# A change to a kernel

A Trainium2 kernel in Tile for eight cores. Each change is traced through the code before it is run; then its result is given, and at the end why.

## The inputs

From the reference program:

~~~python
kernel_name = 'mk_prb_d1_jaxref_r4_57c1df'
_drawn_inputs = setup_float32
def setup_float32(seed: int=0):
    np.random.seed(seed)
    _w = jnp.asarray
    def _L0_attn_setup():
        import jax, jax.numpy as jnp
        import numpy as np
        HEADS = 16
        DIM_HEAD = 64
        B, T, C = (4, 512, 256)
        def apply_rope(x):
            d = x.shape[-1]
            seq_len = x.shape[1]
            inv_freq = 1.0 / 10000.0 ** (jnp.arange(0, d, 2, dtype=jnp.float32) / d)
            pos = jnp.arange(seq_len, dtype=jnp.float32)
            ang = pos[:, None] * inv_freq[None, :]
            sin = jnp.sin(ang)[None]
            cos = jnp.cos(ang)[None]
            x1, x2 = (x[..., 0::2], x[..., 1::2])
            rot = jnp.stack([x1 * cos - x2 * sin, x1 * sin + x2 * cos], axis=-1)
            return rot.reshape(x.shape)
        key = jax.random.key(0)
        ks = jax.random.split(key, 6)
        inner = HEADS * DIM_HEAD
        w = 0.02
        return {'x': jax.random.normal(ks[0], (B, T, C), dtype=jnp.float32), 'Wq': jax.random.normal(ks[1], (C, inner), dtype=jnp.float32) * w, 'Wk': jax.random.normal(ks[2], (C, inner), dtype=jnp.float32) * w, 'Wv': jax.random.normal(ks[3], (C, inner), dtype=jnp.float32) * w, 'Wo': jax.random.normal(ks[4], (inner, C), dtype=jnp.float32) * w, 'bo': jnp.zeros((C,), dtype=jnp.float32)}
    _L0_attn_in = _L0_attn_setup()
    def _L0_ffn_setup():
        import jax, jax.numpy as jnp
        import numpy as np
        B, S, D, E, H, K = (64, 512, 256, 32, 1024, 8)
        key = jax.random.key(0)
        k0, k1, k2, k3 = jax.random.split(key, 4)
        x = jax.random.normal(k0, (B, S, D), jnp.float32)
        gate_w = jax.random.normal(k1, (E, D), jnp.float32) * (1.0 / np.sqrt(D))
        gate_b = jnp.zeros((E,), jnp.float32)
        w1 = jax.random.normal(k2, (E, D + 1, H), jnp.float32) * (1.0 / np.sqrt(D + 1))
        w2 = jax.random.normal(k3, (E, H + 1, D), jnp.float32) * (1.0 / np.sqrt(H + 1))
        return {'x': x, 'gate_w': gate_w, 'gate_b': gate_b, 'w1': w1, 'w2': w2}
    _L0_ffn_in = _L0_ffn_setup()
    _d = {'L0_attn_x': _L0_attn_in['x'], 'L0_attn_Wq': _L0_attn_in['Wq'], 'L0_attn_Wk': _L0_attn_in['Wk'], 'L0_attn_Wv': _L0_attn_in['Wv'], 'L0_attn_Wo': _L0_attn_in['Wo'], 'L0_attn_bo': _L0_attn_in['bo'], 'L0_ffn_gate_w': _L0_ffn_in['gate_w'], 'L0_ffn_gate_b': _L0_ffn_in['gate_b'], 'L0_ffn_w1': _L0_ffn_in['w1'], 'L0_ffn_w2': _L0_ffn_in['w2']}
    _x0 = _d['L0_attn_x']
    _d['L0_attn_x'] = jax.random.normal(jax.random.fold_in(jax.random.key(0), 1), (4, 1024, 256), dtype=_x0.dtype)
    del _x0
    return _d
def setup_float32(seed=0):
    import zlib
    import numpy as np
    out = dict(_drawn_inputs(seed))
    spreads = {'L0_attn_bo': (0.0, 0.1), 'L0_ffn_gate_b': (0.0, 0.1)}
    factors = {'L0_attn_Wq': 8.0, 'L0_attn_Wk': 8.0, 'L0_attn_Wv': 3.311, 'L0_attn_Wo': 3.303}
    for name, (base, spread) in spreads.items():
        noise = np.random.default_rng([zlib.crc32(name.encode()), seed]).standard_normal(out[name].shape)
        drawn = base * np.exp(spread * noise) if base else spread * noise
        out[name] = jnp.asarray(drawn.astype(out[name].dtype))
    for name, factor in factors.items():
        out[name] = (out[name] * factor).astype(out[name].dtype)
    return out
def setup_inputs():
    return {k: jnp.asarray(v).astype(jnp.bfloat16) for k, v in setup_float32(0).items()}
~~~

## The kernel

This version passes the check below. Lines that stand in the diff are not repeated here, as marked.

~~~python
# ... lines 1 to 3 stand in the diff
from concourse import mybir
from concourse.libnrt import get_dma_mask_from_physical, PhysicalAddress
from concourse.replica_groups import logical_to_physical_core_id
BF = mybir.dt.bfloat16
F32 = mybir.dt.float32
ALU = mybir.AluOpType
ACTF = mybir.ActivationFunctionType
def input_shard_spec():
    return {
        "L0_attn_x": (("core_a", "core_b"), None, None),
        "L0_attn_Wq": (None, "hbm"),
        "L0_attn_Wk": (None, "hbm"),
        "L0_attn_Wv": (None, "hbm"),
        "L0_attn_Wo": ("hbm", None),
        "L0_ffn_gate_w": ("hbm", None),
        "L0_ffn_gate_b": ("hbm",),
        "L0_ffn_w1": (("hbm", "core_a", "core_b"), None, None),
        "L0_ffn_w2": (("hbm", "core_a", "core_b"), None, None),
    }
def _bf16(a):
    import ml_dtypes
    return np.ascontiguousarray(a.astype(ml_dtypes.bfloat16))
def _tables():
    d = np.arange(128) % 64
    inv = 1.0 / 10000.0 ** ((2.0 * (d // 2)) / 64.0)
    ang = inv.astype(np.float32)[:, None] * np.arange(1024, dtype=np.float32)[None, :]
    sign = np.where(d % 2 == 0, -1.0, 1.0)[:, None]
    return _bf16(np.stack([np.cos(ang), np.sin(ang) * sign], axis=1))
def kernel(tc, ins, outs):
    nc = tc.nc
    x_d = ins["L0_attn_x"]
# ... lines 35 to 43 stand in the diff
        wpool = es.enter_context(tc.tile_pool(name="work", bufs=2))
# ... lines 45 to 58 stand in the diff
        wq = cpool.tile([128, 2, HD], BF, name="wq")
        wk = cpool.tile([128, 2, HD], BF, name="wk")
# ... lines 61 to 179 stand in the diff
                i = 2 * k + i2
                for h in range(2):
                    for j in range(i + 1):
                        o = j * 256 + (128 if (i2 == 1 and j <= 2 * k) else 0)
                        nc.tensor.matmul(pv[:, i2 * 2 + h, :], pt[:, h, o:o + 128], v_sb[:, j, 2 * p + h, :], start=(j == 0), stop=(j == i))
            nc.vector.reciprocal(out=rec[:, p, k, :].unsqueeze(2), in_=pv[:, :, 64:65])
            nc.vector.tensor_tensor(
                out=o_sb[:, 2 * k:2 * k + 2, 128 * p:128 * p + 128].rearrange("p i (h d) -> p i h d", h=2),
# ... lines 188 to 232 stand in the diff
                    nc.tensor.matmul(ps[:, c * 16:(c + 1) * 16], xn[:, t, c * 128:(c + 1) * 128], m_tok[:, t, :], start=(t == 0), stop=(t == NT - 1))
            for hh in range(2):
# ... lines 235 to 255 stand in the diff
            for c in range(2):
                for e in range(4):
                    o = (c * 4 + e) * 4
                    for k in range(8):
                        nc.tensor.matmul(ps[:, o:o + 4], w2[:, e, k, c * 128:(c + 1) * 128], hT[:, (k * 4 + e) * 4:(k * 4 + e) * 4 + 4], start=False, stop=(k == 7), skip_group_check=True)
            for hh in range(2):
# ... lines 262 to 302 stand in the diff
                    dst = logical_to_physical_core_id(base, node)
                    pa = PhysicalAddress.from_phys(dst, node_id=node)
                    cc.remote_dma(allp[:, k, me], part[:, 2 * k:2 * k + 2, :], remote_sem=sems[2 + k], pid=pa.pnc, routing_id=pa.rid,
                                  dma_engine_mask=get_dma_mask_from_physical(arm.pa.phys, dst))
                    if me == 0:
# ... lines 308 to 362 stand in the diff
~~~

## The check

Each version is built for the chip and then run in the instruction-level simulator with its race detector on. The run must end, and the outputs must be finite and agree with the reference within bounds. A version can fail by a data race, a semaphore race, a deadlock, NaN or inf, wrong values, a read of memory that it has not written, or a refusal by the build. The simulator fills memory that was never written with NaN and refuses most reads of bytes that still belong to an earlier tile. Tile gives a tile its slot at its first write; tiles of one tag take their slots in the order in which the code first writes them, while other ready work may be reordered; a deadlock over slots is found when the kernel is built.

## Change 1, to the kernel above

~~~diff
--- before.py
+++ after.py
@@ -1,3 +1,4 @@
+from contextlib import ExitStack
 import numpy as np
 import concourse.bass as bass
 import concourse.tile as tile
@@ -35,9 +36,9 @@
     out_d = outs[0]
     T, C, HD = 1024, 256, 512
     NT = 8
+    E = mybir.EngineType
     tab_d = nc.inline_tensor(_tables(), name="ropetab")
     id_d = nc.inline_tensor(_bf16(np.eye(128)), name="identm")
-    from contextlib import ExitStack
     es = ExitStack()
     with es:
         cpool = es.enter_context(tc.tile_pool(name="const", bufs=1))
@@ -45,14 +46,13 @@
         ptpool = es.enter_context(tc.tile_pool(name="pt", bufs=3))
         ps2 = es.enter_context(tc.tile_pool(name="ps2", bufs=3, space=bass.MemoryType.PSUM))
         ps1 = es.enter_context(tc.tile_pool(name="ps1", bufs=2, space=bass.MemoryType.PSUM))
-        def S2(dt=F32):
+        es.enter_context(tc.manual_schedule())
+        def S2():
             return ps2.tile([128, 2, 512], F32, tag="s", name="s")
         def S1():
             return ps1.tile([128, 512], F32, tag="m", name="m")
         def S1b():
             return ps1.tile([128, 1024], BF, tag="m", name="mb")
-        SP = mybir.EngineType.SP
-        es.enter_context(tc.manual_schedule(engines={SP}))
         x_sb = cpool.tile([128, NT, C], BF, name="x_sb")
         x_v = x_d[:, :, :].rearrange("o (t p) c -> p (o t) c", p=128)
         ident = cpool.tile([128, 128], BF, name="ident")
@@ -61,119 +61,147 @@
         wv = cpool.tile([128, 2, HD], BF, name="wv")
         tab = cpool.tile([128, 2, T], BF, name="tab")
         gw = cpool.tile([16, C], BF, name="gw")
-        gb = cpool.tile([16, 1], BF, name="gb")
-        bo_b = cpool.tile([128, C], BF, name="bo_b")
+        gb = cpool.tile([1, 16], BF, name="gb")
         wo = cpool.tile([128, 4, C], BF, name="wo")
         w1 = cpool.tile([128, 4, 2, 1024], BF, name="w1")
         w1b = cpool.tile([4, 1024], BF, name="w1b")
         w2 = cpool.tile([128, 4, 8, C], BF, name="w2")
         w2b = cpool.tile([4, C], BF, name="w2b")
-        def ldw(w, n):
-            return dict(out=w[:], in_=ins["L0_attn_" + n][:, :].rearrange("(c p) n -> p c n", p=128))
-        nc.sync.dma_start(out=x_sb[:, 0:2, :], in_=x_v[:, 0:2, :])
-        nc.scalar.dma_start(out=ident[:], in_=id_d[:, :])
-        nc.scalar.dma_start(**ldw(wq, "Wq"))
-        nc.sync.dma_start(out=x_sb[:, 2:4, :], in_=x_v[:, 2:4, :])
-        nc.sync.dma_start(**ldw(wk, "Wk"))
-        nc.scalar.dma_start(out=tab[:], in_=tab_d[:, :, :])
-        nc.sync.dma_start(**ldw(wv, "Wv"))
-        nc.sync.dma_start(out=x_sb[:, 4:8, :], in_=x_v[:, 4:8, :])
-        def load_late(g):
-            if g == 0:
-                nc.sync.dma_start(out=gw[:], in_=ins["L0_ffn_gate_w"][:, :])
-                nc.sync.dma_start(out=gb[:], in_=ins["L0_ffn_gate_b"][:].unsqueeze(1))
-                nc.sync.dma_start(out=bo_b[:], in_=ins["L0_attn_bo"][:].partition_broadcast(128))
-                nc.sync.dma_start(out=w1b[:], in_=ins["L0_ffn_w1"][:, 256, :])
-                nc.sync.dma_start(out=w2b[:], in_=ins["L0_ffn_w2"][:, 1024, :])
-            if g == 1:
-                nc.sync.dma_start(out=wo[:], in_=ins["L0_attn_Wo"][:, :].rearrange("(k p) n -> p k n", p=128))
-            for e in (2 * (g % 2), 2 * (g % 2) + 1):
-                if g < 2:
-                    nc.sync.dma_start(out=w1[:, e], in_=ins["L0_ffn_w1"][e, 0:256, :].rearrange("(c p) h -> p c h", p=128))
-                else:
-                    nc.sync.dma_start(out=w2[:, e], in_=ins["L0_ffn_w2"][e, 0:1024, :].rearrange("(k p) o -> p k o", p=128))
-        oneh = ident[0:4, 0:4].unsqueeze(2).to_broadcast([4, 4, 4])
         stats = cpool.tile([128, NT, 6], F32, name="stats")
         mv = cpool.tile([128, NT, 2], F32, name="mv")
         rstd = cpool.tile([128, NT], F32, name="rstd")
         nmr = cpool.tile([128, NT], F32, name="nmr")
         veps = cpool.tile([128, NT], F32, name="veps")
         mhalf = cpool.tile([128, 2], F32, name="mhalf")
-        nc.gpsimd.memset(mhalf[:], -0.5)
         xn = cpool.tile([128, NT, C], BF, name="xn")
         xnT = cpool.tile([128, 2, T], BF, name="xnT")
-        xb = cpool.tile([128, NT, C], F32, name="xb")
         qk = cpool.tile([128, 2, 4, T], BF, name="qk")
         v_sb = cpool.tile([128, NT, 8, 65], BF, name="v_sb")
-        nc.gpsimd.memset(v_sb[:, :, :, 64:65], 1.0)
-        def prep(k):
+        o_sb = cpool.tile([128, NT, HD], BF, name="o_sb")
+        rec = cpool.tile([128, 4, 4, 4], F32, name="rec")
+        mT = cpool.tile([128, T], BF, name="mT")
+        oT = cpool.tile([128, C], BF, name="oT")
+        m_tok = cpool.tile([128, NT, 16], BF, name="m_tok")
+        snd1 = cpool.tile([128, 8, 8], BF, name="snd1")
+        rcv1 = cpool.tile([128, 8, 8], BF, name="rcv1")
+        snd2 = cpool.tile([128, 8, 8], BF, name="snd2")
+        rcv2 = cpool.tile([128, 8, 8], BF, name="rcv2")
+        gwT = cpool.tile([128, 2, 16], BF, name="gwT")
+        ones1 = cpool.tile([1, 512], BF, name="ones1")
+        ex = cpool.tile([16, T], F32, name="ex")
+        rp = cpool.tile([16, T], F32, name="rp")
+        mx = cpool.tile([16, 8], F32, name="mx")
+        mxe = cpool.tile([16, 8], F32, name="mxe")
+        nmx = cpool.tile([16, 1], F32, name="nmx")
+        sm = cpool.tile([16, 1], F32, name="sm")
+        rs = cpool.tile([16, 1], F32, name="rs")
+        drs = cpool.tile([16, 16], BF, name="drs")
+        mt = cpool.tile([128, 2, 4, 4], BF, name="mt")
+        hT = cpool.tile([128, 128], BF, name="hT")
+        orv = cpool.tile([128, 2, 4, 4], BF, name="orv")
+        part = cpool.tile([128, NT, C], BF, name="part")
+        allp = cpool.tile([128, 4, 8, 2, C], BF, name="allp")
+        oneh = ident[0:4, 0:4].unsqueeze(2).to_broadcast([4, 4, 4])
+        o_v = out_d[:, :, :].rearrange("b (t p) c -> p b t c", p=128)
+        def ldw(w, n):
+            return dict(out=w[:], in_=ins["L0_attn_" + n][:, :].rearrange("(c p) n -> p c n", p=128))
+        def ld_tab(a, b, eng):
+            eng.dma_start(out=tab[:, :, a:b], in_=tab_d[:, :, a:b])
+        def ld_w1(e, c):
+            nc.sync.dma_start(out=w1[:, e, c], in_=ins["L0_ffn_w1"][e, c * 128:(c + 1) * 128, :])
+        def ld_w2(e, h):
+            nc.sync.dma_start(out=w2[:, e, 4 * h:4 * h + 4], in_=ins["L0_ffn_w2"][e, 512 * h:512 * h + 512, :].rearrange("(k p) o -> p k o", p=128))
+        def ln_a(k):
             sl = slice(2 * k, 2 * k + 2)
-            tk = slice(256 * k, 256 * k + 256)
             for t in (2 * k, 2 * k + 1):
                 nc.vector.bn_stats(out=stats[:, t, :], in_=x_sb[:, t, :])
             for t in (2 * k, 2 * k + 1):
                 nc.vector.bn_aggr(out=mv[:, t, :], in_=stats[:, t, :])
             nc.vector.tensor_scalar(out=veps[:, sl], in0=mv[:, sl, 1], scalar1=1e-5, scalar2=None, op0=ALU.add)
             nc.gpsimd.tensor_tensor(out=rstd[:, sl], in0=veps[:, sl], in1=mhalf[:], op=ALU.pow)
+        def ln_b(k, act=False):
+            sl = slice(2 * k, 2 * k + 2)
             nc.vector.scalar_tensor_tensor(out=nmr[:, sl], in0=mv[:, sl, 0], scalar=-1.0, in1=rstd[:, sl], op0=ALU.mult, op1=ALU.mult)
             for t in (2 * k, 2 * k + 1):
-                nc.vector.tensor_scalar(out=xn[:, t, :], in0=x_sb[:, t, :], scalar1=rstd[:, t:t + 1], scalar2=nmr[:, t:t + 1], op0=ALU.mult, op1=ALU.add)
+                if act and t % 2 == 1:
+                    nc.scalar.activation(out=xn[:, t, :], in_=x_sb[:, t, :], func=ACTF.Identity, scale=rstd[:, t:t + 1], bias=nmr[:, t:t + 1])
+                else:
+                    nc.vector.tensor_scalar(out=xn[:, t, :], in0=x_sb[:, t, :], scalar1=rstd[:, t:t + 1], scalar2=nmr[:, t:t + 1], op0=ALU.mult, op1=ALU.add)
+        def tr(k, act=False):
+            tk = slice(256 * k, 256 * k + 256)
             tp = S1b()
             for c in range(2):
                 for i2 in range(2):
                     o = (c * 2 + i2) * 128
                     nc.tensor.transpose(out=tp[:, o:o + 128], in_=xn[:, 2 * k + i2, c * 128:(c + 1) * 128], identity=ident[:])
-            nc.vector.tensor_copy(out=xnT[:, :, tk], in_=tp[:, 0:512].rearrange("p (c t) -> p c t", c=2))
-            for qi, w in enumerate((wq, wk)):
-                ps = S2()
-                pv = ps[:].rearrange("p a (b t) -> p (a b) t", b=2)
-                for p in range(4):
-                    for c in range(2):
-                        nc.tensor.matmul(pv[:, p, :], w[:, c, p * 128:(p + 1) * 128], xnT[:, c, tk], start=(c == 0), stop=(c == 1))
-                xt = wpool.tile([128, 4, 256], BF, tag="xt", name="xt")
-                nc.scalar.copy(out=xt[:], in_=pv)
-                xr = wpool.tile([128, 4, 256], BF, tag="xr", name="xr")
-                nc.sync.dma_start(out=xr[0::2], in_=xt[1::2])
-                nc.sync.dma_start(out=xr[1::2], in_=xt[0::2])
-                t1 = wpool.tile([128, 4, 256], BF, tag="t1", name="t1")
-                nc.vector.tensor_tensor(out=t1[:], in0=xt[:], in1=tab[:, 0, tk].unsqueeze(1).to_broadcast([128, 4, 256]), op=ALU.mult)
-                t2 = wpool.tile([128, 4, 256], BF, tag="t2", name="t2")
-                nc.vector.tensor_tensor(out=t2[:], in0=xr[:], in1=tab[:, 1, tk].unsqueeze(1).to_broadcast([128, 4, 256]), op=ALU.mult)
-                nc.vector.tensor_tensor(out=qk[:, qi, :, tk], in0=t1[:], in1=t2[:], op=ALU.add)
+            src = tp[:, 0:512].rearrange("p (c t) -> p c t", c=2)
+            if act:
+                nc.scalar.copy(out=xnT[:, :, tk], in_=src)
+            else:
+                nc.vector.tensor_copy(out=xnT[:, :, tk], in_=src)
+        st = {}
+        def pj_m(k, qi):
+            tk = slice(256 * k, 256 * k + 256)
+            w = (wq, wk)[qi]
+            ps = S2()
+            pv = ps[:].rearrange("p a (b t) -> p (a b) t", b=2)
+            for p in range(4):
+                for c in range(2):
+                    nc.tensor.matmul(pv[:, p, :], w[:, c, p * 128:(p + 1) * 128], xnT[:, c, tk], start=(c == 0), stop=(c == 1))
+            st["ps", k, qi] = pv
+        def pj_e(k, qi):
+            tk = slice(256 * k, 256 * k + 256)
+            xt = wpool.tile([128, 4, 256], BF, tag="xt", name="xt")
+            nc.scalar.copy(out=xt[:], in_=st["ps", k, qi])
+            xr = wpool.tile([128, 4, 256], BF, tag="xr", name="xr")
+            nc.sync.dma_start(out=xr[0::2], in_=xt[1::2])
+            nc.sync.dma_start(out=xr[1::2], in_=xt[0::2])
+            st["xt", k, qi] = xt
+            st["xr", k, qi] = xr
+        def rp_1(k, qi):
+            tk = slice(256 * k, 256 * k + 256)
+            t1 = wpool.tile([128, 4, 256], BF, tag="t1", name="t1")
+            nc.vector.tensor_tensor(out=t1[:], in0=st["xt", k, qi][:], in1=tab[:, 0, tk].unsqueeze(1).to_broadcast([128, 4, 256]), op=ALU.mult)
+            st["t1", k, qi] = t1
+        def rp_2(k, qi):
+            tk = slice(256 * k, 256 * k + 256)
+            t2 = wpool.tile([128, 4, 256], BF, tag="t2", name="t2")
+            nc.vector.tensor_tensor(out=t2[:], in0=st["xr", k, qi][:], in1=tab[:, 1, tk].unsqueeze(1).to_broadcast([128, 4, 256]), op=ALU.mult)
+            nc.vector.tensor_tensor(out=qk[:, qi, :, tk], in0=st["t1", k, qi][:], in1=t2[:], op=ALU.add)
+        def pv_m(k):
             ps = S2()
             for i2 in range(2):
                 t = 2 * k + i2
                 for c in range(2):
                     nc.tensor.matmul(ps[:, i2, :], xnT[:, c, t * 128:(t + 1) * 128], wv[:, c, :], start=(c == 0), stop=(c == 1))
-            nc.scalar.copy(out=v_sb[:, sl, :, 0:64], in_=ps[:].rearrange("p i (h d) -> p i h d", h=8))
-        def prep_res(k):
-            for t in (2 * k, 2 * k + 1):
-                nc.gpsimd.tensor_tensor(out=xb[:, t, :], in0=x_sb[:, t, :], in1=bo_b[:], op=ALU.add)
-        o_sb = cpool.tile([128, NT, HD], BF, name="o_sb")
-        rec = cpool.tile([128, 4, 4, 4], F32, name="rec")
-        def scores(k, p):
-            pt = ptpool.tile([128, 2, 1920], BF, tag="pt", name="pt")
-            for u in range(k + 1):
-                ps = S2()
-                for jj in range(2):
-                    j = 2 * u + jj
-                    q0 = 256 * k + (128 if j == 2 * k + 1 else 0)
-                    N = 256 * (k + 1) - q0
-                    for h in range(2):
-                        r = slice(64 * h, 64 * h + 64)
-                        nc.tensor.matmul(ps[:, h, jj * 256:jj * 256 + N], qk[r, 1, p, j * 128:(j + 1) * 128], qk[r, 0, p, q0:q0 + N], start=True, stop=True)
-                W = 512 if u < k else 384
-                nc.scalar.activation(out=pt[:, :, 512 * u:512 * u + W], in_=ps[:, :, 0:W], func=ACTF.Exp, scale=0.125)
-            b = 512 * k
-            for h in range(2):
-                dv = pt[:, h, b:b + 512].rearrange("p (j x) -> p j x", j=2)[:, :, 0:128] if k < 3 else None
-                if dv is None:
+            st["pv", k] = ps
+        def pv_e(k):
+            nc.scalar.copy(out=v_sb[:, 2 * k:2 * k + 2, :, 0:64], in_=st["pv", k][:].rearrange("p i (h d) -> p i h d", h=8))
+        units = [(k, p, u) for k in range(4) for p in range(4) for u in [k] + list(range(k))]
+        def s_mm(k, p, u):
+            ps = S2()
+            for jj in range(2):
+                j = 2 * u + jj
+                q0 = 256 * k + (128 if j == 2 * k + 1 else 0)
+                N = 256 * (k + 1) - q0
+                for h in range(2):
+                    r = slice(64 * h, 64 * h + 64)
+                    nc.tensor.matmul(ps[:, h, jj * 256:jj * 256 + N], qk[r, 1, p, j * 128:(j + 1) * 128], qk[r, 0, p, q0:q0 + N], start=True, stop=True)
+            st["s", k, p, u] = ps
+        def s_exp(k, p, u):
+            if u == k:
+                st["pt", k, p] = ptpool.tile([128, 2, 1920], BF, tag="pt", name="pt")
+            pt = st["pt", k, p]
+            W = 512 if u < k else 384
+            nc.scalar.activation(out=pt[:, :, 512 * u:512 * u + W], in_=st["s", k, p, u][:, :, 0:W], func=ACTF.Exp, scale=0.125)
+            if u == k:
+                b = 512 * k
+                for h in range(2):
                     for jj in range(2):
-                        nc.gpsimd.affine_select(out=pt[:, h, b + 256 * jj:b + 256 * jj + 128], in_=pt[:, h, b + 256 * jj:b + 256 * jj + 128], pattern=[[1, 128]], compare_op=ALU.is_ge, fill=0.0, base=0, channel_multiplier=-1)
-                else:
-                    nc.gpsimd.affine_select(out=dv, in_=dv, pattern=[[0, 2], [1, 128]], compare_op=ALU.is_ge, fill=0.0, base=0, channel_multiplier=-1)
-            return pt
-        def av(k, p, pt):
+                        o = b + 256 * jj
+                        nc.gpsimd.affine_select(out=pt[:, h, o:o + 128], in_=pt[:, h, o:o + 128], pattern=[[1, 128]], compare_op=ALU.is_ge, fill=0.0, base=0, channel_multiplier=-1)
+        def av(k, p):
+            pt = st["pt", k, p]
             ps = S1()
             pv = ps[:, 0:260].rearrange("p (n d) -> p n d", n=4)
             for i2 in range(2):
@@ -188,45 +216,35 @@
                 in0=pv[:, :, 0:64].rearrange("p (i h) d -> p i h d", i=2),
                 in1=rec[:, p, k, :].rearrange("p (i h) -> p i h", i=2).unsqueeze(3).to_broadcast([128, 2, 2, 64]),
                 op=ALU.mult)
-        mT = cpool.tile([128, T], BF, name="mT")
-        oT = cpool.tile([128, C], BF, name="oT")
-        nc.gpsimd.memset(mT[:], 0.0)
-        nc.gpsimd.memset(oT[:], 0.0)
-        m_tok = cpool.tile([128, NT, 16], BF, name="m_tok")
-        snd1 = cpool.tile([128, 8, 8], BF, name="snd1")
-        rcv1 = cpool.tile([128, 8, 8], BF, name="rcv1")
-        snd2 = cpool.tile([128, 8, 8], BF, name="snd2")
-        rcv2 = cpool.tile([128, 8, 8], BF, name="rcv2")
-        def routing():
-            gwT = cpool.tile([128, 2, 16], BF, name="gwT")
+        def rt_gw():
             tp = S1b()
             for c in range(2):
                 nc.tensor.transpose(out=tp[:, c * 16:(c + 1) * 16], in_=gw[:, c * 128:(c + 1) * 128], identity=ident[0:16, 0:16])
             nc.vector.tensor_copy(out=gwT[:].rearrange("p c e -> p (c e)"), in_=tp[:, 0:32])
-            gbf = cpool.tile([16, 1], F32, name="gbf")
-            nc.vector.tensor_copy(out=gbf[:], in_=gb[:])
-            rt = cpool.tile([16, 3, T], F32, name="rt")
-            lg, ex, rp, sel = rt[:, 0, :], rt[:, 1, :], rt[:, 2, :], rt[:, 2, :]
+        def rt_log():
             ps = S2()
             for n in range(2):
                 for c in range(2):
-                    nc.tensor.matmul(ps[0:16, n, :], gwT[:, c, :], xnT[:, c, n * 512:(n + 1) * 512], start=(c == 0), stop=(c == 1))
-            nc.scalar.activation(out=lg.rearrange("p (a b) -> p a b", a=2), in_=ps[0:16, :, :], func=ACTF.Identity, bias=gbf[:])
-            mx = cpool.tile([16, 8], F32, name="mx")
-            nc.vector.max(out=mx[:], in_=lg)
-            nmx = cpool.tile([16, 1], F32, name="nmx")
+                    nc.tensor.matmul(ps[0:16, n, :], gwT[:, c, :], xnT[:, c, n * 512:(n + 1) * 512], start=(c == 0), stop=False)
+                nc.tensor.matmul(ps[0:16, n, :], gb[:], ones1[:], start=False, stop=True)
+            st["lg"] = ps
+            nc.vector.max(out=mx[:], in_=ps[0:16, :, :].rearrange("p a b -> p (a b)"))
             nc.vector.tensor_scalar(out=nmx[:], in0=mx[:, 0:1], scalar1=-1.0, scalar2=None, op0=ALU.mult)
-            sm = cpool.tile([16, 1], F32, name="sm")
-            nc.scalar.activation(out=ex, in_=lg, func=ACTF.Exp, bias=nmx[:], accum_out=sm[:])
-            nc.vector.match_replace(out=rp, in_to_replace=mx[:], in_values=lg, imm_value=-3.0e38)
-            nc.vector.tensor_tensor(out=sel, in0=lg, in1=rp, op=ALU.not_equal)
-            rs = cpool.tile([16, 1], F32, name="rs")
+        def rt_exp():
+            nc.scalar.activation(out=ex[:].rearrange("p (a b) -> p a b", a=2), in_=st["lg"][0:16, :, :], func=ACTF.Exp, bias=nmx[:], accum_out=sm[:])
+            nc.scalar.activation(out=mxe[:], in_=mx[:], func=ACTF.Exp, bias=nmx[:])
+        def rt_sel():
+            nc.vector.match_replace(out=rp[:], in_to_replace=mxe[:], in_values=ex[:], imm_value=0.0)
             nc.vector.reciprocal(out=rs[:], in_=sm[:])
-            nc.vector.scalar_tensor_tensor(out=mT[0:16, :], in0=ex, scalar=rs[:], in1=sel, op0=ALU.mult, op1=ALU.mult)
+            nc.vector.tensor_scalar(out=drs[:], in0=ident[0:16, 0:16], scalar1=rs[:], scalar2=None, op0=ALU.mult)
+        def rt_sub():
+            nc.vector.tensor_tensor(out=mT[0:16, :], in0=ex[:], in1=rp[:], op=ALU.subtract)
+        def rt_tok():
             ps = S1()
             for t in range(NT):
-                nc.tensor.matmul(ps[:, t * 16:(t + 1) * 16], mT[:, t * 128:(t + 1) * 128], ident[:, 0:16], start=True, stop=True)
+                nc.tensor.matmul(ps[:, t * 16:(t + 1) * 16], mT[0:16, t * 128:(t + 1) * 128], drs[:], start=True, stop=True)
             nc.vector.tensor_copy(out=m_tok[:].rearrange("p t e -> p (t e)"), in_=ps[:, 0:128])
+        def rt_mrg():
             ps = S1()
             for c in range(2):
                 for t in range(NT):
@@ -235,21 +253,24 @@
                 nc.vector.tensor_copy(
                     out=snd1[:].rearrange("p (b s) (c e) -> p b s c e", s=2, c=2)[:, :, hh],
                     in_=ps[:, 0:32].rearrange("p (c b e) -> p b c e", c=2, b=4))
-        def ffn(hh_v, cc, sem2):
-            mt = cpool.tile([128, 2, 4, 4], BF, name="mt")
+        def ffn_in():
             nc.vector.tensor_copy(
                 out=mt[:].rearrange("p c e b -> p b c e").unsqueeze(2),
                 in_=rcv1[:].rearrange("p (b s) (c e) -> p b s c e", s=2, c=2)[:, :, bass.ds(hh_v, 1)])
-            ps = S1()
+        def ffn_1(e):
+            if e == 0:
+                st["h"] = S2()
+            ps = st["h"][:, 0, :]
+            if e == 0:
+                for k in range(8):
+                    nc.tensor.matmul(ps[:, k * 16:(k + 1) * 16], w1b[:, k * 128:(k + 1) * 128], oneh, start=True, stop=False, skip_group_check=True)
             for k in range(8):
-                nc.tensor.matmul(ps[:, k * 16:(k + 1) * 16], w1b[:, k * 128:(k + 1) * 128], oneh, start=True, stop=False, skip_group_check=True)
-            for e in range(4):
-                for k in range(8):
-                    o = (k * 4 + e) * 4
-                    for c in range(2):
-                        nc.tensor.matmul(ps[:, o:o + 4], w1[:, e, c, k * 128:(k + 1) * 128], mt[:, c, e, :], start=False, stop=(c == 1), skip_group_check=True)
-            hT = cpool.tile([128, 128], BF, name="hT")
-            nc.scalar.activation(out=hT[:], in_=ps[:, 0:128], func=ACTF.Gelu)
+                o = (k * 4 + e) * 4
+                for c in range(2):
+                    nc.tensor.matmul(ps[:, o:o + 4], w1[:, e, c, k * 128:(k + 1) * 128], mt[:, c, e, :], start=False, stop=(c == 1), skip_group_check=True)
+        def ffn_g():
+            nc.scalar.activation(out=hT[:], in_=st["h"][:, 0, 0:128], func=ACTF.Gelu)
+        def ffn_2():
             ps = S1()
             for c in range(2):
                 nc.tensor.matmul(ps[:, c * 16:(c + 1) * 16], w2b[:, c * 128:(c + 1) * 128], oneh, start=True, stop=False, skip_group_check=True)
@@ -262,41 +283,61 @@
                 nc.vector.tensor_copy(
                     out=snd2[:].rearrange("p (b s) (c e) -> p b s c e", s=2, c=2)[:, :, hh],
                     in_=ps[:, 0:32].rearrange("p (c e b) -> p b c e", c=2, e=4))
-        def ffn_back(hh_v):
-            orv = cpool.tile([128, 2, 4, 4], BF, name="orv")
+        def ffn_back():
             nc.vector.tensor_copy(
                 out=orv[:].rearrange("p c b e -> p b c e").unsqueeze(2),
                 in_=rcv2[:].rearrange("p (b s) (c e) -> p b s c e", s=2, c=2)[:, :, bass.ds(hh_v, 1)])
             tp = S1b()
             for c in range(2):
                 nc.tensor.transpose(out=tp[0:16, c * 128:(c + 1) * 128], in_=orv[:, c].rearrange("p b e -> p (b e)"), identity=ident[:])
-            nc.vector.tensor_copy(out=oT[0:16, :], in_=tp[0:16, 0:256])
-        part = cpool.tile([128, NT, C], BF, name="part")
-        def finish_tile(i, last=False):
+            nc.vector.tensor_scalar(out=oT[0:16, :], in0=tp[0:16, 0:256], scalar1=rs[:], scalar2=None, op0=ALU.mult)
+        def ft(i):
             tp = S1b()
             for p in range(4):
                 nc.tensor.transpose(out=tp[:, p * 128:(p + 1) * 128], in_=o_sb[:, i, p * 128:(p + 1) * 128], identity=ident[:])
-            ot = wpool.tile([128, 4, 128], BF, tag="ot", name="ot")
-            if last and i % 2 == 1:
-                nc.scalar.copy(out=ot[:].rearrange("p k q -> p (k q)"), in_=tp[:, 0:512])
-            else:
-                nc.vector.tensor_copy(out=ot[:].rearrange("p k q -> p (k q)"), in_=tp[:, 0:512])
-            ps = S2() if last else S1()
-            pv = ps[:, 0, 0:C] if last else ps[:, 0:C]
-            for p in range(4):
-                nc.tensor.matmul(pv, ot[:, p, :], wo[:, p, :], start=(p == 0), stop=False)
-            nc.tensor.matmul(pv, mT[:, i * 128:(i + 1) * 128], oT[:], start=False, stop=True)
-            nc.vector.scalar_tensor_tensor(out=part[:, i, :], in0=xb[:, i, :], scalar=0.5, in1=pv, op0=ALU.mult, op1=ALU.add)
-        allp = cpool.tile([128, 4, 8, 2, C], BF, name="allp")
-        pid = nc.vector.partition_id()
-        hh_v = nc.vector.snap(pid % 2)
-        o_v = out_d[:, :, :].rearrange("b (t p) c -> p b t c", p=128)
+            ot = wpool.tile([128, 4, 128], BF, tag="ot", name="ot", bufs=4)
+            nc.vector.tensor_copy(out=ot[:].rearrange("p k q -> p (k q)"), in_=tp[:, 0:512])
+            st["ot", i] = ot
+        def psum_out(i, pv, ps_, first, last):
+            if first:
+                nc.tensor.matmul(pv, mT[:, i * 128:(i + 1) * 128], oT[:], start=True, stop=False, skip_group_check=True)
+            for n, (w_, p) in enumerate(ps_):
+                nc.tensor.matmul(pv, w_, wo[:, p, :], start=False, stop=(last and n == len(ps_) - 1), skip_group_check=True)
+        def fw(i):
+            pv = S1()[:, 0:C]
+            psum_out(i, pv, [(st["ot", i][:, p, :], p) for p in range(4)], True, True)
+            nc.vector.scalar_tensor_tensor(out=part[:, i, :], in0=x_sb[:, i, :], scalar=0.5, in1=pv, op0=ALU.mult, op1=ALU.add)
+        def last_t():
+            tp = S1b()
+            for i2 in range(2):
+                for p in range(3):
+                    nc.tensor.transpose(out=tp[:, (i2 * 3 + p) * 128:(i2 * 3 + p + 1) * 128], in_=o_sb[:, 6 + i2, p * 128:(p + 1) * 128], identity=ident[:])
+            ot = wpool.tile([128, 2, 3, 128], BF, tag="otl", name="otl", bufs=1)
+            nc.vector.tensor_copy(out=ot[:].rearrange("p i k q -> p (i k q)"), in_=tp[:, 0:768])
+            st["otl"] = ot
+        def last_w():
+            st["acc"] = S2()
+            for i2 in range(2):
+                psum_out(6 + i2, st["acc"][:, i2, 0:C], [(st["otl"][:, i2, p, :], p) for p in range(3)], True, False)
+        def last_end():
+            tp = S1b()
+            ot = wpool.tile([128, 2, 128], BF, tag="ote", name="ote", bufs=1)
+            for i2 in range(2):
+                nc.tensor.transpose(out=tp[:, i2 * 128:(i2 + 1) * 128], in_=o_sb[:, 6 + i2, 384:512], identity=ident[:])
+            nc.vector.tensor_copy(out=ot[:].rearrange("p i q -> p (i q)"), in_=tp[:, 0:256])
+            for i2 in range(2):
+                psum_out(6 + i2, st["acc"][:, i2, 0:C], [(ot[:, i2, :], 3)], False, True)
+                nc.vector.scalar_tensor_tensor(out=part[:, 6 + i2, :], in0=x_sb[:, 6 + i2, :], scalar=0.5, in1=st["acc"][:, i2, 0:C], op0=ALU.mult, op1=ALU.add)
         with tc.collective(replica_groups=[list(range(8))], shared_outs=[rcv1[:], rcv2[:], allp[:]], sems=6) as cc:
             sems = cc.sems
-            def finish(k):
-                for i in (2 * k, 2 * k + 1):
-                    finish_tile(i, last=(k == 3))
-                for arm in tc.SwitchCoreId([mybir.EngineType.Pool], n=256):
+            def a2a_1():
+                cc.remote_dma_broadcast_einops(rcv1[:], snd1[:], remote_sem=sems[0], rearrange="R p S f -> S p R f")
+                cc.wait_inc(sems[0], 16, acquire=[rcv1[:]])
+            def a2a_2():
+                cc.remote_dma_broadcast_einops(rcv2[:], snd2[:], remote_sem=sems[1], rearrange="R p S f -> S p R f")
+                cc.wait_inc(sems[1], 16, acquire=[rcv2[:]])
+            def send(k):
+                for arm in tc.SwitchCoreId([E.Pool], n=256):
                     me = arm.logical % 8
                     base = arm.logical - me
                     node = arm.node_id_4
@@ -308,55 +349,106 @@
                         tot = sum(get_dma_mask_from_physical(logical_to_physical_core_id(base + r, node), dst).bit_count() for r in range(8))
                         cc.wait_inc(sems[2 + k], tot, acquire=[allp[:, k]])
             def collect(k):
-                E = mybir.EngineType
-                for arm in tc.SwitchCoreId([E.DVE, E.SP, E.Activation], n=256):
+                engs = [E.DVE, E.SP] + ([E.Activation] if k == 3 else [])
+                av_ = allp[:, k].rearrange("p (b s) t c -> p b s t c", s=2)
+                for arm in tc.SwitchCoreId(engs, n=256):
                     if arm.logical % 8 == 0:
                         fo = wpool.tile([128, 4, 2, C], BF, tag="fo", name="fo")
-                        av_ = allp[:, k].rearrange("p (b s) t c -> p b s t c", s=2)
-                        nc.vector.tensor_tensor(out=fo[:], in0=av_[:, :, 0], in1=av_[:, :, 1], op=ALU.add)
                         for t2 in range(2):
-                            (nc.sync if t2 == 0 else nc.scalar).dma_start(out=o_v[:, :, 2 * k + t2, :], in_=fo[:, :, t2, :])
-            prev = [None]
-            def attn(k):
-                for p in range(4):
-                    pt = scores(k, p)
-                    if prev[0] is not None:
-                        av(*prev[0])
-                    prev[0] = (k, p, pt)
-            prep(0)
-            prep(1)
-            load_late(0)
-            attn(0)
-            prep(2)
-            load_late(1)
-            attn(1)
-            prep(3)
-            load_late(2)
-            load_late(3)
-            routing()
-            cc.remote_dma_broadcast_einops(rcv1[:], snd1[:], remote_sem=sems[0], rearrange="R p S f -> S p R f")
-            attn(2)
-            for k in range(4):
-                prep_res(k)
-            cc.wait_inc(sems[0], 16, acquire=[rcv1[:]])
-            ffn(hh_v, cc, sems[1])
-            cc.remote_dma_broadcast_einops(rcv2[:], snd2[:], remote_sem=sems[1], rearrange="R p S f -> S p R f")
-            for p in range(2):
-                pt = scores(3, p)
-                av(*prev[0])
-                prev[0] = (3, p, pt)
-            cc.wait_inc(sems[1], 16, acquire=[rcv2[:]])
-            ffn_back(hh_v)
-            finish(0)
-            finish(1)
-            for p in range(2, 4):
-                pt = scores(3, p)
-                av(*prev[0])
-                prev[0] = (3, p, pt)
-            finish(2)
-            collect(0)
-            collect(1)
-            av(*prev[0])
-            finish(3)
-            collect(2)
+                            nc.vector.tensor_tensor(out=fo[:, :, t2], in0=av_[:, :, 0, t2], in1=av_[:, :, 1, t2], op=ALU.add)
+                            eng = nc.scalar if k == 3 and t2 == 1 else nc.sync
+                            eng.dma_start(out=o_v[:, :, 2 * k + t2, :], in_=fo[:, :, t2, :])
+            nc.sync.dma_start(out=x_sb[:, 0:2, :], in_=x_v[:, 0:2, :])
+            nc.scalar.dma_start(out=ident[:], in_=id_d[:, :])
+            nc.scalar.dma_start(**ldw(wq, "Wq"))
+            nc.sync.dma_start(**ldw(wk, "Wk"))
+            nc.scalar.dma_start(out=x_sb[:, 2:4, :], in_=x_v[:, 2:4, :])
+            ld_tab(0, 256, nc.sync)
+            nc.sync.dma_start(**ldw(wv, "Wv"))
+            ld_tab(256, 1024, nc.scalar)
+            nc.sync.dma_start(out=x_sb[:, 4:8, :], in_=x_v[:, 4:8, :])
+            nc.gpsimd.memset(mhalf[:], -0.5)
+            pid = nc.vector.partition_id()
+            hh_v = nc.vector.snap(pid % 2)
+            ln_a(0)
+            ln_b(0, act=True)
+            nc.gpsimd.memset(v_sb[:, :, :, 64:65], 1.0)
+            nc.gpsimd.memset(ones1[:], 1.0)
+            ln_a(1)
+            tr(0, act=True)
+            pj_m(0, 0)
+            pj_e(0, 0)
+            ln_b(1, act=True)
+            pj_m(0, 1)
+            pj_e(0, 1)
+            tr(1, act=True)
+            rp_1(0, 0)
+            rp_1(0, 1)
+            pv_m(0)
+            pv_e(0)
+            pj_m(1, 0)
+            pj_e(1, 0)
+            rp_2(0, 0)
+            pj_m(1, 1)
+            pj_e(1, 1)
+            rp_2(0, 1)
+            nc.gpsimd.memset(mT[:], 0.0)
+            nc.gpsimd.memset(oT[:], 0.0)
+            nc.gpsimd.memset(mT[32:33, :], 0.5)
+            nc.sync.dma_start(out=gw[:], in_=ins["L0_ffn_gate_w"][:, :])
+            nc.sync.dma_start(out=gb[:], in_=ins["L0_ffn_gate_b"][:].unsqueeze(0))
+            nc.sync.dma_start(out=oT[32:33, :], in_=ins["L0_attn_bo"][:].unsqueeze(0))
+            def ld_bias():
+                nc.sync.dma_start(out=w1b[:], in_=ins["L0_ffn_w1"][:, 256, :])
+                nc.sync.dma_start(out=w2b[:], in_=ins["L0_ffn_w2"][:, 1024, :])
+                nc.sync.dma_start(out=wo[:], in_=ins["L0_attn_Wo"][:, :].rearrange("(k p) n -> p k n", p=128))
+            plan = {
+                0: [(rp_1, 1, 0), (pv_m, 1)],
+                1: [(pv_e, 1), (rp_2, 1, 0), (rp_1, 1, 1)],
+                2: [(rp_2, 1, 1), (ln_a, 2)],
+                3: [(ln_b, 2), (tr, 2), (ld_w1, 0, 0)],
+                4: [(pj_m, 2, 0), (ld_w1, 0, 1)],
+                5: [(pj_e, 2, 0), (pj_m, 2, 1), (ln_a, 3)],
+                6: [(pj_e, 2, 1), (rp_1, 2, 0), (ld_w1, 1, 0), (pv_m, 2), (ln_b, 3)],
+                7: [(pv_e, 2), (rp_2, 2, 0), (tr, 3), (ld_w1, 1, 1)],
+                8: [(rp_1, 2, 1), (rp_2, 2, 1), (pj_m, 3, 0), (ld_w1, 2, 0)],
+                9: [(pj_e, 3, 0), (pj_m, 3, 1), (rt_gw,)],
+                10: [(pj_e, 3, 1), (rp_1, 3, 0), (ld_w1, 2, 1), (pv_m, 3)],
+                11: [(pv_e, 3), (rt_log,), (ld_w1, 3, 0)],
+                12: [(rt_exp,), (rp_2, 3, 0), (rp_1, 3, 1), (ld_w1, 3, 1)],
+                13: [(rt_sel,), (ld_w2, 0, 0), (ld_w2, 0, 1)],
+                14: [(rt_sub,), (ld_w2, 1, 0), (ld_w2, 1, 1)],
+                15: [(rp_2, 3, 1), (rt_tok,), (ld_w2, 2, 0), (ld_w2, 2, 1)],
+                16: [(rt_mrg,), (a2a_1,), (ld_w2, 3, 0), (ld_w2, 3, 1), (ld_bias,)],
+                20: [(ffn_in,), (ffn_1, 0)],
+                21: [(ffn_1, 1)],
+                22: [(ffn_1, 2)],
+                23: [(ffn_1, 3)],
+                24: [(ffn_g,)],
+                25: [(ffn_2,), (a2a_2,)],
+                30: [(ffn_back,)],
+                31: [(ft, 0)],
+                32: [(ft, 1), (fw, 0)],
+                33: [(ft, 2), (fw, 1), (send, 0)],
+                34: [(ft, 3), (fw, 2)],
+                35: [(ft, 4), (fw, 3), (send, 1)],
+                36: [(ft, 5), (fw, 4)],
+                37: [(fw, 5), (send, 2), (collect, 0)],
+                38: [(last_t,), (collect, 1)],
+                39: [(last_w,), (collect, 2)],
+            }
+            n = len(units)
+            s_mm(*units[0])
+            s_mm(*units[1])
+            for i in range(n):
+                if i + 2 < n:
+                    s_mm(*units[i + 2])
+                s_exp(*units[i])
+                if i > 0 and units[i - 1][:2] != units[i][:2]:
+                    av(*units[i - 1][:2])
+                for f, *args in plan.get(i, []):
+                    f(*args)
+            av(3, 3)
+            last_end()
+            send(3)
             collect(3)
~~~

### Trace

1. The diff, hunk by hunk.
 - Imports and setup: `ExitStack` moves to the top, and `E` becomes the engine-type name.
 - Schedule: `tc.manual_schedule()` replaces the SP-only form. The "s" pool has 3 slots of 2 banks and the "m" pool 2 slots of 1 bank.
 - Tiles: `gb` becomes [1, 16]. `bo_b`, `xb`, `rt` and `gbf` go. `ones1`, `mxe`, `drs`, `ex` and `rp` come.
 - `prep` is split into `ln_a`, `ln_b`, `tr`, `pj_m`, `pj_e`, `rp_1`, `rp_2`, `pv_m` and `pv_e`. `scores` becomes `s_mm` and `s_exp` over `units`.
 - Routing: the gate bias is added by a matmul, and the selection uses exponentials. `rs` moves into `drs` and `oT`.
 - FFN: its first accumulation moves to an "s" tile held over several units.
 - Finish: `ft`, `fw`, `last_t`, `last_w`, `last_end`; tags "ot" (4 slots), "otl" and "ote". The output bias enters through row 32 of `mT` and `oT`.
 - Collectives: `a2a_1`, `a2a_2`, `send`, `collect`; six semaphores as before.
 - Main order: loads, a prologue, then a loop with a `plan` dictionary.

2. Space. PSUM is 3*2 + 2*1 = 8 banks, which is exactly the 8 of the Trainium skill's PSUM page. In SBUF the constants come to about 144,300 bytes. Work is 16,384 + 4,096 + 1,536 + 512 + 8,192 = 30,720, and "pt" is 3*7,680 = 23,040. The sum is about 198,000 against about 212,992. It fits.

3. Slots of tag "s". Does `s_mm(units[i + 2])` wait on something behind itself? At i=4, after `s_exp(4)`, the live tiles are units 5 and 6 and the tile of `pj_m(2, 0)`. At i=5 `s_mm(7)` needs a slot, and `s_exp(5)` gives it on ScalarE. That instruction depends only on unit 5's matmuls, already issued, and precedes `pj_e(2, 0)` there. From i=20 to 24 the FFN tile occupies one slot; `s_mm(23)` at i=21 takes the slot that `s_exp(21)` frees. At i=39 units 38 and 39 are read, so `st["acc"]` has room. There is no cycle if each engine keeps its own order.

4. Unit list. `for u in [k] + list(range(k))` gives k=0: units 0 to 3; k=1: units 4 to 11; k=2: units 12 to 23; k=3: units 24 to 39. The total is 40. So units[4] = (1, 0, 1) and units[5] = (1, 0, 0).

5. Prologue. Are the first two scores covered? `rp_2(0, 0)` and `rp_2(0, 1)` write `qk[:, 0, :, 0:256]` and `qk[:, 1, :, 0:256]` before `s_mm(*units[0])`. Units 0 to 3 read only tokens 0 to 255. Covered. For k=1 the prologue does `pj_m` and `pj_e` of both projections, but no `rp_1` or `rp_2`.

6. Loop trips for k=1.
 - i=0: `s_mm(2)`, `s_exp(0)`, then `(rp_1, 1, 0), (pv_m, 1)`.
 - i=1: `s_mm(3)`, `s_exp(1)`, `av(0, 0)`, then `(pv_e, 1), (rp_2, 1, 0), (rp_1, 1, 1)`. This writes `qk[:, 0, :, 256:512]`, the queries.
 - i=2: `s_mm(*units[4])` is issued first; `s_exp(2)` and `av(0, 1)` follow. Only then does the plan run `(rp_2, 1, 1)`.

7. What does unit 4 read at i=2? With u=1, j is 2 and 3. For j=2, q0 = 256 and N = 256. The stationary operand is `qk[r, 1, p, j * 128:(j + 1) * 128]` = `qk[r, 1, 0, 256:384]`; for j=3 it is `qk[r, 1, 0, 384:512]`. These are keys of tokens 256 to 511.

8. Who writes these keys? The only writer of `qk` is `nc.vector.tensor_tensor(out=qk[:, qi, :, tk], ...)` in `rp_2`. For qi=1 and k=1 that is `rp_2(1, 1)`, which stands in `2: [(rp_2, 1, 1), (ln_a, 2)]`. In the loop body `if i + 2 < n: s_mm(*units[i + 2])` precedes `for f, *args in plan.get(i, [])`. The read therefore precedes the write in the code. Dependencies follow code order, so the later write waits for the matmuls as a write after a read; it does not supply them. `qk` is a tile of a `bufs=1` pool with no memset, so these bytes have never been written.

9. Could a schedule rescue it? `tc.manual_schedule()` keeps the written order, and with the tracked write-after-read edge the key write cannot come first anyway. The read of unwritten bytes occurs on every schedule, and on every core. The unwritten bytes are NaN, so the scores in `st["s", 1, 0, 1]` would be NaN and `s_exp` would carry them into `pt`.

10. Do the other blocks have the same fault? k=2: unit 12 is issued at i=10; `rp_2(2, 0)` runs at i=7 and `rp_2(2, 1)` at i=8. k=3: unit 24 is issued at i=22; the rotations end at i=15. Values: `pv_e(1)` runs at i=1, before the first `av(1, 0)`. Only k=1 is late, by one trip.

11. Routing. `mx` and `st["lg"]` both go through the same Exp with bias `nmx`, so `mxe` should match entries of `ex`. `match_replace` puts 0 there, and `ex - rp` keeps the eight. `rs` is restored through `drs` in `rt_tok` and through `oT` in `ffn_back`. `ones1` is set by a memset before `rt_log`; `gb` is loaded before the loop. This closes.

12. Bias row. `mT[32:33]` is 0.5 and `oT[32:33]` holds `bo`. The two memsets to 0.0 come before both. `rt_sub` and `ffn_back` write only rows 0 to 15. `x_sb` times 0.5 and `bo` times 0.5, added over the two halves, give the whole residual and bias. This closes.

13. Accumulation. `last_w` starts the two groups in different banks of `acc`, and `last_end` adds the fourth head pair with `start=False`. The bits of each bank stay as the first matmul left them, which fits the Trainium skill's PSUM rule. `w1b`, `w2b` and `wo` load at i=16, before i=20 and i=32.

14. Collectives. `send(k)` follows both `part` tiles of each k: `fw(1)` before `send(0)`, `fw(3)` before `send(1)`, `fw(5)` before `send(2)`. Each uses `sems[2 + k]`. No mixing shows in the printed lines.

15. Weighing. The finding of steps 7 to 9 is certain: unit 4's matmuls take keys of tokens 256 to 511 before `rp_2(1, 1)` has written them. Nothing earlier fails. The direct description is a read of memory never written; its other possible appearance is NaN in the scores. The forecast is the unwritten read.

Verdict before the run: it reads memory that it has not written, or goes out of bounds (chance of passing: 4 in 100).

### Result

The version read memory that it had not written, or went out of bounds.

~~~text
concourse.bass_interp.WorkerFailure: Worker process crashed during simulation: 1 (exit code 1), 2 (exit code 1), 3 (exit code 1), 4 (exit code 1), 5 (exit code 1), 6 (exit code 1), 7 (exit code 1), 8 (exit code 1)
Worker 1 raised RuntimeError: Attempt to read data for sbuf tensor qk_132 (id: 27) accessed memory that's uninitialized
(The other workers' errors are in this exception's `raised`, and on stderr.)
~~~

## Trying a fix

Step 8 found this fault. The message names `qk_132` as uninitialized: `s_mm(*units[4])` at i=2 reads key tokens 256 to 511 before `(rp_2, 1, 1)` from the plan's row 2 writes them. The repair must issue that rotation by the end of row 1, behind `(rp_1, 1, 1)`.

~~~diff
--- before.py
+++ after.py
@@ -405,6 +405,6 @@
             plan = {
                 0: [(rp_1, 1, 0), (pv_m, 1)],
-                1: [(pv_e, 1), (rp_2, 1, 0), (rp_1, 1, 1)],
-                2: [(rp_2, 1, 1), (ln_a, 2)],
+                1: [(pv_e, 1), (rp_2, 1, 0), (rp_1, 1, 1), (rp_2, 1, 1)],
+                2: [(ln_a, 2)],
                 3: [(ln_b, 2), (tr, 2), (ld_w1, 0, 0)],
                 4: [(pj_m, 2, 0), (ld_w1, 0, 1)],
~~~

Row 1 now writes both projections of tokens 256 to 511 before unit 4 is issued. The rotation's `xt` and `xr` come from the prologue and its `t1` from just before it, so no slot waits on later work and no space is added. Rows 7, 8 and 12, 15 already precede units 12 and 24. The remaining risk is a fault hidden so far, in the routing by exponentials, the held FFN tile or the late collectives. Chance of passing: 80 in 100.

The patched version passed the check.

The run confirms that with `(rp_2, 1, 1)` in row 1 the version passes the check; the patched version was not run on a chip. The patch cures the fault: the keys are now written in code order before unit 4's matmuls, which then wait for them. It gives up the rotation's place in row 2, where it stood behind `s_mm(*units[4])` and `av(0, 1)`.

## Why change 1 failed

The deciding rule is about code order: where the first write of some bytes stands after their first read, Tile's tracking orders the write behind the read and cannot supply the data. It rests on the printed loop and on how Tile tracks accesses; the check's stated refusal of unwritten memory does the rest. In the kernel before the change, the call `prep(1)` stood before `attn(0)` in the code.

By the code, a chip would compute that block's scores from leftover bytes, so it would be harmed (not run).

The trace in hindsight. The forecast was right, and steps 6 to 8 decided it. The recount agrees: 40 units, unit 12 issued at i=10 and unit 24 at i=22, and about 198,000 bytes of SBUF. Step 9 rests on a guess where it says `tc.manual_schedule()` "keeps the written order", though its write-after-read argument stands without it; its NaN path was not run, because the read was refused first. The patched version's pass settles the routing, bias-row, accumulation and collective doubts of steps 11 to 14 for the simulator only. No second fault showed.

To carry over. When a block's work is spread over a software-pipelined plan, compare the trip at which each look-ahead matmul is issued with the trip that writes its operands, counting whether the plan runs before or after the look-ahead within a trip.
